# A change to a kernel

A Trainium2 kernel in raw Bass. Each change is traced through the code before it is run; then its result is given, and at the end why.

## The inputs

From the reference program:

~~~python
kernel_name = 'mk_adj_resnorm_d4_adj_r2_a528d3'
~~~

The reference program's inputs, by name, type and shape:

~~~text
x: float32 [4096, 128]
adj: float32 [4096, 4096]
L0_gnn_t: float32 [1]
L0_gnn_alpha: float32 [1]
L0_gnn_W: float32 [128, 128]
L0_gnn_b: float32 [128]
L1_gnn_kernel: float32 [128, 128]
L1_gnn_bias: float32 [128]
L2_gnn_t: float32 []
L2_gnn_alpha: float32 []
L2_gnn_beta: float32 []
L3_gnn_Wq: float32 [128, 128]
L3_gnn_bq: float32 [128]
L3_gnn_Wk: float32 [128, 128]
L3_gnn_bk: float32 [128]
L3_gnn_Wv: float32 [128, 128]
L3_gnn_bv: float32 [128]
L3_gnn_Ws: float32 [128, 128]
L3_gnn_bs: float32 [128]
L3_gnn_Wb: float32 [384, 1]
~~~

## The kernel

This version passes the check below. Parts that the changes do not touch are left out, as marked.

~~~python
from contextlib import ExitStack
import concourse.bass as bass
from concourse import mybir
F32 = mybir.dt.float32
F32R = mybir.dt.float32r
BF16 = mybir.dt.bfloat16
ALU = mybir.AluOpType
ACT = mybir.ActivationFunctionType
AX = mybir.AxisListType
P = 128
N = 4096
D = 128
NT = N // P
CW = 512
NC = N // CW
CT = CW // P
GROUPS = 4
GT = NT // GROUPS
HW = 256
HC = N // HW
HT = HW // P
QW = 1024
NQ = N // QW
HEADS, C = 4, 32
EPS = 1e-5
MASKED = -1.0e30
FLOOR = -1.0e29
def wait(eng, sem, value):
    if isinstance(value, int) and value <= 0:
        return
    eng.wait_ge(sem, value)
def apart(eng, passed):
    eng.sem_inc(passed, 1)
class Chain:
    def __init__(self, eng, sem, per):
        self.eng, self.sem, self.per = eng, sem, per
    def round(self, j):
        self.base, self.k = self.per * j, 0
    def add(self, ins):
        ins.then_inc(self.sem, 1)
        self.k += 1
    def sync(self):
        self.eng.wait_ge(self.sem, self.base + self.k)
    def link(self, ins):
        self.add(ins)
        self.sync()
    def done(self):
        assert self.k == self.per, (self.k, self.per)
def lagged(eng, n, lag, body):
    for j in range(2):
        body(j, j)
    with eng.Fori(1, n // 2) as t:
        for b in range(2):
            body(2 * t + b, b)
    for j in range(n, n + lag):
        body(j, j % 2)
def inside(j, n):
    return not isinstance(j, int) or 0 <= j < n
def graph_layers(nc, a):
    ctx = ExitStack()
    with ctx:
        def sem(name):
            return ctx.enter_context(nc.semaphore(name))
        def sb(name, shape, dt=F32, at=ctx):
            return at.enter_context(nc.sbuf_tensor(name, shape, dt))
        def ps(name, shape):
            return ctx.enter_context(nc.psum_tensor(name, shape, F32))
        pair = [ps(f"pair{k}", [P, QW]) for k in range(2)]
        turned = [ps(f"turned{k}", [P, CW]) for k in range(3)]
        sums = ps("sums", [P, CW])
        banks = [pair[0][:, 0:CW], pair[0][:, CW:QW], pair[1][:, 0:CW], pair[1][:, CW:QW]]
        xa = sb("xa", [P, N])
        xb = sb("xb", [P, N])
        ident = sb("ident", [P, P])
        stack = sb("stack", [P, C])
        ones = sb("ones", [P, 1])
        w0 = sb("w0", [D, D])
        w1 = sb("w1", [D, D])
        bias0 = sb("bias0", [P, D])
        bias1 = sb("bias1", [P, D])
        wq = sb("wq", [D, D])
        wk = sb("wk", [D, HEADS, 4, C])
        bq = sb("bq", [P, 1])
        bk = sb("bk", [P, HEADS])
        wv = sb("wv", [D, D])
        ws = sb("ws", [D, D])
        bias_v = sb("bias_v", [P, D])
        bias_s = sb("bias_s", [P, D])
        gate_w = sb("gate_w", [P, 3 * D])
# ... lines 90 to 92 left out
        alpha0, alpha2, beta2 = scal[:, 0:1], scal[:, 1:2], scal[:, 2:3]
        keep0, sig_e, sig_d, sig2, negsig2 = (scal[:, k:k + 1] for k in range(3, 8))
# ... lines 95 to 102 left out
        rest_dram = nc.dram_tensor("rest_dram", (2, HC, P, HW), F32, kind="Internal").ap()
        q_dram = nc.dram_tensor("q_dram", (2, HEADS * C, N), F32, kind="Internal").ap()
# ... lines 105 to 109 left out
        keep_xt = sb("keep_xt", [D, N], F32, l01)
        part = [sb(f"part{b}", [P, GROUPS, CW], F32, l01) for b in range(2)]
# ... lines 112 to 124 left out
        mix = [sb(f"mix{k}", [P, 2, HW], F32, l2) for k in range(4)]
        st_hi = [sb(f"st_hi{b}", [D, HW], F32R, l2) for b in range(2)]
        st_lo = [sb(f"st_lo{b}", [D, HW], F32R, l2) for b in range(2)]
        agg2 = sb("agg2", [D, HW], F32, l2)
        lin2 = sb("lin2", [P, HW], F32, l2)
# ... lines 130 to 164 left out
        dots = sb("dots", [P, 5, HT], F32, l3)
        l3.close()
        x_loaded = [sem(f"x_loaded{g}") for g in range(GROUPS)]
        consts_in = sem("consts_in")
        N_CONST = 22
        passed_dve, passed_pool, passed_sp = (sem(f"passed_{e}") for e in ("dve", "pool", "sp"))
        setup_dve = sem("setup_dve")
        setup_act = sem("setup_act")
        setup_pool = sem("setup_pool")
        keep_ready = sem("keep_ready")
        cols_in = [sem(f"cols_in{g}") for g in range(GROUPS)]
        agg_mm = [sem(f"agg_mm{l}") for l in range(2)]
        part_done = sem("part_done")
        agg_out = [sem(f"agg_out{l}") for l in range(2)]
        lin_mm = [sem(f"lin_mm{l}") for l in range(2)]
        lin_chain = [sem(f"lin_chain{l}") for l in range(2)]
        rstd_pool = [sem(f"rstd_pool{l}") for l in range(4)]
# ... lines 182 to 200 left out
        agg2_out = sem("agg2_out")
        nat2 = sem("nat2")
        fin2 = sem("fin2")
# ... lines 204 to 241 left out
        FIN2 = 7
        FIN3 = 8
        PPA, PPD = 5, 7
        PPM = 7
        UNITS = HT * NQ
        LAG2 = UNITS + 3
        STEPS = HEADS * HT
        QUADS = NT // 4
# ... lines 250 to 260 left out
        def tile(jj, s):
            return not isinstance(jj, int) or 0 <= STEPS * jj + s < STEPS * HC
        def order(jj, s, q):
            if s < 0:
                jj, s = jj - 1, s + STEPS
            who, k = take[s, q]
            return who, (n_act if who == "act" else n_dve) * jj + k
        def used(jj, s, q):
            if s < 0:
                jj, s = jj - 1, s + STEPS
            na = max(k for (t, r), (w, k) in take.items() if w == "act" and (t, r) <= (s, q))
            nd = [k for (t, r), (w, k) in take.items() if w == "dve" and (t, r) <= (s, q)]
            return n_act * jj + na + 1, n_dve * jj + (max(nd) + 1 if nd else 0)
        def projections_over(eng):
            for b in range(2):
                eng.wait_ge(q_saved[b], 16 * NC // 2)
                eng.wait_ge(skip_saved[b], 16 * 2 * NC // 2)
        def one(ap):
            return ap.rearrange("o p n -> (o p) n")
        block = ctx.enter_context(nc.Block())
        @block.sync
        def _(sp):
            def load(dst, src):
                sp.dma_start(dst, src).then_inc(consts_in, 16)
            def load_cols(j, g):
                src = a_cols[bass.ds(2 * j, 2), :, g * GT:(g + 1) * GT, :].rearrange("h p m n -> p h m n")
                sp.dma_start(cols[g][:, :, :, :], src).then_inc(cols_in[g], 16)
            for g in range(GROUPS):
                m = slice(g * GT * D, (g + 1) * GT * D)
                src = a["x"].rearrange("(t p) d -> p t d", p=P)[:, g * GT:(g + 1) * GT, :]
                sp.dma_start(xa[:, m].rearrange("p (t d) -> p t d", d=D), src).then_inc(x_loaded[g], 16)
                load_cols(0, g)
                if g == 0:
                    load(ident[:, :], a["ident"])
                    load(w0[:, :], a["w0_t"])
                    load(bias0[:, :], a["b0"].partition_broadcast(P))
                    for t, name in ((alpha0, "alpha0"), (alpha2, "alpha2"), (beta2, "beta2")):
                        load(t, a[name].partition_broadcast(P))
            load(keep_xt[:, :], a["x_t"])
            for t, name in ((stack, "stack"), (w1, "w1"), (wv, "wv"), (ws, "ws"), (wq, "wq"),
                            (bq, "bq"), (bk, "bk")):
                load(t[:, :], a[name])
            for h in range(HEADS):
                load(wk[:, h, :, :], a["wk"][:, C * h:C * h + C].rearrange("d (o c) -> d o c", o=1)
                     .broadcast_to([D, 4, C]))
            for t, name in ((bias1, "b1"), (bias_v, "bv"), (bias_s, "bs")):
                load(t[:, :], a[name].partition_broadcast(P))
            load(gate_w[:, :], a["wb"].partition_broadcast(P))
            for l in range(2):
                if l == 1:
                    for g in range(GROUPS):
                        sp.wait_ge(agg_mm[0], GROUPS * (NC - 1) + g + 1)
                        sp.wait_ge(part_done, GROUPS * (NC - 1) + g + 1)
                        load_cols(0, g)
                with sp.Fori(1, NC) as j:
                    for g in range(GROUPS):
                        sp.wait_ge(agg_mm[l], GROUPS * (j - 1) + g + 1)
                        if l == 0:
                            sp.wait_ge(part_done, GROUPS * (j - 1) + g + 1)
                        load_cols(j, g)
            def load_rows2(jj, i):
                src = one(a_rows[bass.ds(HT * jj + i, 1), :, :])
                sp.dma_start(rows2[i][:, :], src).then_inc(rows2_in[i], 16)
            def body2(jj, b):
                for u in range(UNITS):
                    if u == 0 and inside(jj, HC):
                        wait(sp, sc2_out, UNITS * jj)
                        load_rows2(jj, 1)
                    if u == NQ and inside(jj, HC) and not (isinstance(jj, int) and jj == HC - 1):
                        wait(sp, sc2_out, UNITS * jj + NQ)
                        load_rows2(jj + 1, 0)
                    if inside(jj - 1, HC):
                        n = UNITS * (jj - 1) + u
                        wait(sp, mix_done, 2 * (n - 3))
                        src = a_cols[bass.ds(jj - 1, 1), :, 4 * u:4 * u + 4, :].rearrange("o p m n -> (o p) m n")
                        sp.dma_start(cols2[u % 4][:, :, :], src).then_inc(cols2_in[u % 4], 16)
# ... lines 337 to 345 left out
            def load_q(jj, h):
                src = q_dram[:, C * h:C * h + C, bass.ds(HW * jj, HW)]
                for pair_ in range(2):
                    dst = qs[h][2 * C * pair_:2 * C * pair_ + 2 * C, :].bitcast(F32)
                    sp.dma_start(dst, src).then_inc(q_in[h], 16)
            def load_rows3(jj, n):
                i, k = n // NQ, n % NQ
                src = one(a_rows[bass.ds(HT * jj + i, 1), :, QW * k:QW * k + QW])
                sp.dma_start(rows3[k % 2][:, :], src).then_inc(rows3_in[k % 2], 16)
            def load_rest(jj):
                src = rest_dram[:, bass.ds(jj, 1), :, :].rearrange("w o p n -> (o p) w n")
                sp.dma_start(rest_in[:, :, :], src).then_inc(rest_loaded, 16)
# ... lines 358 to 372 left out
            def step3(jj):
                for h, quarters in enumerate(((0, 1, 2, 3), (4, 5), (6, 7), ())):
                    if not (isinstance(jj, int) and jj == HC - 1):
                        for n in quarters:
                            sp.wait_ge(mask_done, HT * NQ * (jj + 1) + n - 1)
                            load_rows3(jj + 1, n)
                        sp.wait_ge(sc3_mm, NQ * (STEPS * jj + HT * (h + 1)))
                        load_q(jj + 1, h)
                    if h == 1 and not (isinstance(jj, int) and jj == 0):
                        sp.wait_ge(diff_pool, 2 * jj)
                        apart(sp, passed_sp)
                        sp.wait_ge(dots_done, 4 * jj)
                        apart(sp, passed_sp)
                        load_rest(jj)
# ... lines 387 to 391 left out
        def _(pe):
            for l in range(2):
                x_in, w = (xa, w0) if l == 0 else (xb, w1)
                def body(j, b, l=l, x_in=x_in, w=w):
                    def aggregate(groups):
                        if not inside(j, NC):
                            return
                        for g in groups:
                            if g == 0:
                                wait(pe, agg_out[l], j - 1)
                            pe.wait_ge(cols_in[g], 16 * (j + 1 + NC * l))
                            if isinstance(j, int) and j == 0:
                                if l == 0:
                                    pe.wait_ge(x_loaded[g], 16)
                                else:
                                    pe.wait_ge(lin_chain[0], CHAIN01[0] * (g + 1) * GT // CT)
                            for m in range(GT):
                                t = g * GT + m
                                mm = pe.matmul(pair[b][:, 0:CW].rearrange("p (h n) -> p h n", h=2),
                                               x_in[:, t * D:(t + 1) * D], cols[g][:, :, m, :],
                                               start=(t == 0), stop=(t == NT - 1))
                            mm.then_inc(agg_mm[l], 1)
                    aggregate((0,))
                    if inside(j - 1, NC):
                        o = 1 - b
                        if isinstance(j, int) and j == 1 and l == 0:
                            pe.wait_ge(consts_in, 16 * N_CONST)
                            pe.wait_ge(setup_pool, 2)
                        pe.wait_ge(agg_out[l], j)
                        wait(pe, lin_chain[l], CHAIN01[l] * (j - 2))
                        for i in range(CT):
                            mm = pe.matmul(turned[o][:, i * P:(i + 1) * P], agg[o][:, i * P:(i + 1) * P], w[:, :],
                                           start=True, stop=True)
                        if l == 0:
                            pe.wait_ge(part_done, GROUPS * j)
                            if inside(j - 2, NC):
                                pe.wait_ge(lin_chain[0], CHAIN01[0] * (j - 2) + 2)
                            for i in range(CT):
                                for g in range(GROUPS):
                                    mm = pe.matmul(sums[:, i:i + 1], part[o][:, g, i * P:(i + 1) * P], ones[:, :],
                                                   start=(g == 0), stop=(g == GROUPS - 1))
                        mm.then_inc(lin_mm[l], 1)
                    aggregate(range(1, GROUPS))
                    if l == 1 and inside(j - 1, NC):
                        pe.wait_ge(xn_done, CT * j)
                        wait(pe, lo_done, j - 1)
                        for i in range(CT):
                            mm = pe.transpose(turned[2][:, i * P:(i + 1) * P], xn[:, i * P:(i + 1) * P], ident[:, :])
                        mm.then_inc(xn_turn, 1)
                lagged(pe, NC, 1, body)
            def turn(r, slot, v, s):
                wait(pe, mix_done, r - 1)
                for m in range(2):
                    t = 4 * v + 2 * s + m
                    for i in range(HT):
                        mm = pe.transpose(turned[slot][:, m * HW + i * P:m * HW + (i + 1) * P],
                                          prob[turn.b][i][:, t * P:(t + 1) * P], ident[:, :])
                mm.then_inc(turn2, 1)
            def mix_product(r, v, s):
                pe.wait_ge(mix_done, r + 1)
                for m in range(2):
                    t = 4 * v + 2 * s + m
                    mm = pe.matmul(sums[:, 0:HW], xa[:, t * D:(t + 1) * D], mix[(2 * v + s) % 4][:, m, :],
                                   start=(t == 0), stop=(t == NT - 1))
                mm.then_inc(mix_mm, 1)
            def body2(jj, b):
                for u in range(UNITS):
                    i, k = divmod(u, NQ)
                    tau = UNITS * jj + u
                    v = (u - LAG2) % UNITS
                    c = jj + (u - LAG2) // UNITS
                    r = 2 * (tau - LAG2)
                    def scores(half_):
                        if not inside(jj, HC):
                            return
                        if half_ == 0:
                            if u == 0:
                                pe.wait_ge(st_done, 2 * (jj + 1))
                            wait(pe, sc2_out, tau - 1)
                        m = slice(k * QW + half_ * CW, k * QW + (half_ + 1) * CW)
                        o = pair[k % 2][:, half_ * CW:(half_ + 1) * CW]
                        rows = slice(i * P, (i + 1) * P)
                        pe.matmul(o, st_hi[b][:, rows], xn_hi[:, m], start=True, stop=False)
                        pe.matmul(o, st_lo[b][:, rows], xn_hi[:, m], start=False, stop=False)
                        mm = pe.matmul(o, st_hi[b][:, rows], xn_lo[:, m], start=False, stop=True)
                        if half_ == 1:
                            mm.then_inc(sc2_mm, 1)
                    turn.b = (b + (u - LAG2) // UNITS) % 2
                    scores(0)
                    if inside(c, HC):
                        if v == 0:
                            pe.wait_ge(scaled2, HT * (c + 1))
                        turn(r, 0, v, 0)
                    if inside(c - (v == 0), HC):
                        mix_product(r - 1, (v - 1) % UNITS, 1)
                    scores(1)
                    if inside(c, HC):
                        turn(r + 1, 1, v, 1)
                        if v == 0:
                            wait(pe, agg2_out, c)
                        mix_product(r, v, 0)
                    if u == 5 and inside(jj - 2, HC):
                        pe.wait_ge(agg2_out, jj - 1)
                        wait(pe, fin2, FIN2 * (jj - 2))
                        for i2 in range(HT):
                            mm = pe.transpose(turned[2][:, i2 * P:(i2 + 1) * P], agg2[:, i2 * P:(i2 + 1) * P], ident[:, :])
                        mm.then_inc(nat2, 1)
            pe.wait_ge(lo_done, NC)
            pe.wait_ge(hi_done, NC)
# ... lines 501 to 566 left out
            def head_natural(jj, g):
                gg = HEADS * jj + g
                pe.wait_ge(headt_out, gg + 1)
                for i in range(HT):
                    mm = pe.matmul(sums[:, C * i:C * i + C], headt[:, i * P:(i + 1) * P], stack[:, :],
                                   start=True, stop=True)
                mm.then_inc(head_nat, 1)
            def step3(jj, s):
                h, i = divmod(s, HT)
                def scores(k):
                    if tile(jj, s):
                        scores3(jj, h, i, k)
                def turns(lag, quads):
                    if tile(jj, s - lag):
                        turns3(jj, s - lag, quads)
                def products(lag, quads):
                    if tile(jj, HT * (h - lag)):
                        values(jj, h - lag, quads)
                scores(0)
                turns(2, (3,))
                if i == 1:
                    products(1, (0, 1))
                turns(2, (4,))
                if i == 0:
                    products(2, (6,))
                turns(2, (5,))
                scores(1)
                if i == 0:
                    products(2, (7,))
                if i == 1:
                    products(1, (2,))
                turns(2, (6,))
                scores(2)
                if i == 1:
                    products(1, (3,))
                turns(2, (7,))
                turns(1, (0,))
                scores(3)
                turns(1, (2, 1))
                if i == 0 and tile(jj, HT * (h - 2)):
                    head_natural(jj, h - 2)
                if i == 1:
                    products(1, (4, 5))
# ... lines 610 to 617 left out
                step3(HC, s)
        @block.scalar
        def _(act):
            act.wait_ge(consts_in, 16 * N_CONST)
            act.activation(sig_e, alpha2, ACT.Exp, scale=-1.0).then_inc(setup_act, 1)
            def body1(j, b):
                if inside(j - 1, NC):
                    act.wait_ge(lin_chain[1], CHAIN01[1] * j)
                    wait(act, rn_pool, 2 * (j - 1))
                    for i in range(CT):
                        act.activation(sq[:, i * P:(i + 1) * P], xa[:, bass.ds(CW * (j - 1) + i * P, P)],
                                       ACT.Square, accum_out=ssq[:, 0, i:i + 1]).then_inc(sq_done, 1)
                if inside(j, NC):
                    act.wait_ge(agg_mm[1], GROUPS * (j + 1))
                    wait(act, lin_mm[1], j - 1)
                    act.copy(agg[b][:, :], pair[b][:, 0:CW]).then_inc(agg_out[1], 1)
                if inside(j - 1, NC):
                    act.wait_ge(xn_turn, j)
                    act.copy(xn_hi[:, bass.ds(CW * (j - 1), CW)], turned[2][:, :]).then_inc(hi_done, 1)
            lagged(act, NC, 1, body1)
            def exp_scale(jj, b, i):
                n = HT * jj + i
                act.wait_ge(max2, n + 1)
                act.activation(prob[b][i][:, :], prob[b][i][:, :], ACT.Exp, bias=negmax2[:, i:i + 1],
                               accum_out=den2[:, i:i + 1]).then_inc(exp2, 1)
                act.wait_ge(exp2, n + 1)
                act.wait_ge(nrm_chain, 3 * (n + 1))
                act.activation(prob[b][i][:, :], prob[b][i][:, :], ACT.Copy,
                               scale=nrm2[:, 2, i:i + 1]).then_inc(scaled2, 1)
            def body2(jj, b):
                if inside(jj - 1, HC):
                    exp_scale(jj - 1, 1 - b, 1)
                if inside(jj - 2, HC):
                    act.wait_ge(mix_mm, 2 * UNITS * (jj - 1))
                    wait(act, nat2, jj - 2)
                    act.copy(agg2[:, :], sums[:, 0:HW]).then_inc(agg2_out, 1)
                if inside(jj, HC):
                    exp_scale(jj, b, 0)
            lagged(act, HC, 2, body2)
            act.wait_ge(x3_done, HC)
            def project(j, b):
                if inside(j, NC):
                    wait(act, x3_turn, j - 1)
                    act.copy(x3c[b][:, :], xb[:, bass.ds(CW * j, CW)]).then_inc(x3c_done, 1)
                if inside(j, NC):
                    act.wait_ge(x3_turn, j + 1)
                    wait(act, pp_mm, PPM * (j - 1))
                    act.copy(x3t[b][:, :], sums[:, :]).then_inc(x3t_done, 1)
                if inside(j - 1, NC):
                    c = 1 - b
# ... lines 668 to 675 left out
            def exps(jj, s, half_):
                sg = STEPS * jj + s
                h, i = divmod(s % STEPS, HT)
                if half_ == 0:
                    act.wait_ge(max3, sg + 1)
                m = slice(half_ * N // 2, (half_ + 1) * N // 2)
                act.activation(score[s % 2][:, m], score[s % 2][:, m], ACT.Exp, bias=negmax3[:, s % 2:s % 2 + 1],
                               accum_out=den3[:, h, half_, i:i + 1]).then_inc(exp3, 1)
            def out_of_psum(jj, s, quads):
                for q in quads:
                    who, n = order(jj, s, q)
                    if who == "act":
                        act.wait_ge(turn_a, n + 1)
                        i = s % HT
                        act.copy(probt[:, 4 * q:4 * q + 4, i * P:(i + 1) * P],
                                 turned[take[s % STEPS, q][1] % 2][:, :].rearrange("p (m n) -> p m n", m=4))\
                            .then_inc(ev_a, 1)
            def step3(jj, s):
                h, i = divmod(s, HT)
                if tile(jj, s - 1):
                    exps(jj, s - 1, 0)
                if i == 0 and tile(jj, HT * (h - 2)):
                    gg = HEADS * jj + h - 2
                    act.wait_ge(pv_mm, gg + 1)
                    wait(act, head_nat, gg)
                    act.copy(headt[:, :], sums[:, 0:HW]).then_inc(headt_out, 1)
                if tile(jj, s - 2):
                    out_of_psum(jj, s - 2, range(4, QUADS))
                if tile(jj, s - 1):
                    exps(jj, s - 1, 1)
                    out_of_psum(jj, s - 1, range(4))
                if s == 4 and tile(jj, -1):
                    act.wait_ge(dots_done, 4 * jj)
                    act.activation(dots[:, 2, :], dots[:, 1, :], ACT.Exp, scale=-1.0).then_inc(gate_act, 1)
            for s in range(STEPS):
                if s == 1:
                    projections_over(act)
                step3(0, s)
            with act.Fori(1, HC) as jj:
                for s in range(STEPS):
# ... lines 716 to 719 left out
        def _(pool):
            pool.memset(ones[:, :], 1.0).then_inc(setup_pool, 1)
            pool.memset(half[:, :], -0.5).then_inc(setup_pool, 1)
            pool.wait_ge(setup_pool, 2)
            def inverse_root(out, tmp, in_, least, op, n, sem_, count):
                apart(pool, passed_pool)
                pool.tensor_scalar(tmp, in_, least, None, op).then_inc(sem_, 1)
                pool.wait_ge(sem_, count + 1)
                pool.tensor_tensor(out, tmp, half[:, 0:1].to_broadcast([P, n]), ALU.pow).then_inc(sem_, 1)
            for l in range(2):
                def body(j, b, l=l):
                    if inside(j - 1, NC):
                        pool.wait_ge(lin_chain[l], CHAIN01[l] * j - 4)
                        inverse_root(rstd[:, :], var_e[:, :], mv[:, :, 1], EPS, ALU.add, CT, rstd_pool[l], 2 * (j - 1))
                        if l == 1:
                            pool.wait_ge(sq_done, CT * j)
                            inverse_root(ssq[:, 2, :], ssq[:, 1, :], ssq[:, 0, :], 1e-16, ALU.max, CT, rn_pool, 2 * (j - 1))
                lagged(pool, NC, 1, body)
                if l == 0:
                    pool.wait_ge(lin_chain[0], CHAIN01[0] * NC)
                    inverse_root(dis[:, :], dis_t[:, :], rowsum[:, :], 1.0, ALU.max, NT, dis_done, 0)
            pool.wait_ge(lo_done, 1)
            pool.wait_ge(hi_done, 1)
            def body2(jj, b):
                if inside(jj, HC):
                    wait(pool, sc2_mm, UNITS * (jj - 1))
                    pool.tensor_copy(st_hi[b][:, :], xn_hi[:, bass.ds(HW * jj, HW)].bitcast(F32)).then_inc(st_done, 1)
                    pool.tensor_copy(st_lo[b][:, :], xn_lo[:, bass.ds(HW * jj, HW)].bitcast(F32)).then_inc(st_done, 1)
                if inside(jj - 2, HC):
                    pool.wait_ge(fin2, FIN2 * (jj - 1))
                    inverse_root(rstd[:, 0:HT], var_e[:, 0:HT], mv[:, 0:HT, 1], EPS, ALU.add, HT, rstd_pool[2], 2 * (jj - 2))
            lagged(pool, HC, 2, body2)
            def store(j, b):
                pool.wait_ge(pp_dve, PPD * j + 3)
                for c in range(2):
                    dst = one(rest_dram[0, bass.ds(2 * j + c, 1), :, :])
                    pool.dma_start(dst, skip_out[b][:, c * HW:(c + 1) * HW]).then_inc(skip_saved[b], 16)
                pool.dma_start(q_dram[:, :, bass.ds(CW * j, CW)].rearrange("w p n -> p w n"),
                               q_out[b][:, :, :].bitcast(F32)).then_inc(q_saved[b], 16)
# ... lines 759 to 766 left out
            def residual3(jj):
                pool.wait_ge(att_done, HEADS * HT * (jj + 1))
                pool.wait_ge(rest_loaded, 16 * (jj + 1))
                wait(pool, fin3, FIN3 * jj)
                pool.tensor_tensor(diff[:, :], skip_in, att[:, :], ALU.subtract).then_inc(diff_pool, 1)
                pool.tensor_tensor(base[:, :], att[:, :], x3_in, ALU.add).then_inc(diff_pool, 1)
# ... lines 773 to 784 left out
            def step3(jj, b):
                last = isinstance(jj, int) and jj >= HC - 1
                first = isinstance(jj, int) and jj == 0
                if not last:
                    masks3(jj + 1, 1 - b, range(0, 3))
                if not first:
                    residual3(jj - 1)
                if not last:
                    masks3(jj + 1, 1 - b, range(3, 6))
                if not first:
                    finish3(jj - 1)
                if not last:
                    masks3(jj + 1, 1 - b, range(6, HT * NQ))
# ... lines 798 to 809 left out
            pool.wait_ge(stored, 16 * HC)
        @block.vector
        def _(dve):
            def setup():
                dve.wait_ge(consts_in, 16 * N_CONST)
                for g in range(GROUPS):
                    dve.wait_ge(x_loaded[g], 16)
                dve.tensor_scalar(keep0, alpha0, -1.0, 1.0, ALU.mult, ALU.add).then_inc(setup_dve, 1)
                dve.wait_ge(setup_dve, 1)
                dve.tensor_scalar(keep_xt[:, :], keep_xt[:, :], keep0, None, ALU.mult).then_inc(setup_dve, 1)
                dve.tensor_tensor(gate_out[:, :], gate_w[:, 0:D], gate_w[:, 2 * D:3 * D], ALU.add).then_inc(setup_dve, 1)
                dve.tensor_tensor(gate_skip[:, :], gate_w[:, D:2 * D], gate_w[:, 2 * D:3 * D], ALU.subtract).then_inc(setup_dve, 1)
                dve.wait_ge(setup_act, 1)
                dve.tensor_scalar(sig_d, sig_e, 1.0, None, ALU.add).then_inc(setup_dve, 1)
                dve.wait_ge(setup_dve, 5)
                dve.reciprocal(sig2, sig_d).then_inc(setup_dve, 1)
                dve.wait_ge(setup_dve, 6)
                dve.tensor_scalar(negsig2, sig2, -1.0, None, ALU.mult).then_inc(setup_dve, 1)
                dve.wait_ge(setup_dve, 7)
            for l in range(2):
                x_res, x_out = (xa, xb) if l == 0 else (xb, xa)
                chain = Chain(dve, lin_chain[l], CHAIN01[l])
                def body(j, b, l=l, x_res=x_res, x_out=x_out, chain=chain):
                    def row_sums(groups):
                        if l == 0 and inside(j, NC):
                            for g in groups:
                                if g == 0:
                                    wait(dve, lin_mm[0], j - 1)
                                dve.wait_ge(cols_in[g], 16 * (j + 1))
                                dve.tensor_reduce(part[b][:, g, :].rearrange("p (h n) -> p h n", h=2),
                                                  cols[g][:, :, :, :].rearrange("p h m n -> p h n m"),
                                                  AX.X, ALU.add).then_inc(part_done, 1)
                    row_sums(range(2))
                    if inside(j - 1, NC):
# ... lines 844 to 877 left out
                        if l == 1:
# ... lines 879 to 881 left out
                            for i in range(CT):
                                dve.tensor_scalar(xn[:, i * P:(i + 1) * P], xa[:, bass.ds(CW * (j - 1) + i * P, P)],
                                                  ssq[:, 2, i:i + 1], None, ALU.mult).then_inc(xn_done, 1)
                    row_sums(range(2, GROUPS))
                    if l == 0 and isinstance(j, int) and j == 0:
                        setup()
                    if l == 0 and inside(j, NC):
                        dve.wait_ge(agg_mm[0], GROUPS * (j + 1))
                        dve.scalar_tensor_tensor(agg[b][:, :], pair[b][:, 0:CW], alpha0,
                                                 keep_xt[:, bass.ds(CW * j, CW)], ALU.mult, ALU.add)\
                            .then_inc(agg_out[0], 1)
# ... lines 893 to 919 left out
            def body2(jj, b):
                for u in range(UNITS):
                    i, k = divmod(u, NQ)
                    tau = UNITS * jj + u
                    v = (u - LAG2) % UNITS
                    c = jj + (u - LAG2) // UNITS
                    r = 2 * (tau - LAG2)
                    if inside(c, HC):
                        mix_tiles(r, 0, v, 0, c)
                    if u == 1 and inside(jj - 1, HC):
                        norm2(jj - 1, 1)
                    if u == 5 and inside(jj, HC):
                        norm2(jj, 0)
                    if inside(jj, HC):
                        dve.wait_ge(sc2_mm, tau + 1)
                        if k == 0:
                            dve.wait_ge(rows2_in[i], 16 * (jj + 1))
                        wait(dve, turn2, 2 * UNITS * (jj - 2) + 4 * k + 4)
                        apart(dve, passed_dve)
                        m = slice(k * QW, (k + 1) * QW)
                        dve.tensor_tensor_reduce(prob[b][i][:, m], pair[k % 2][:, :], rows2[i][:, m], beta2, -3.0e38,
                                                 ALU.mult, ALU.max, qmax2[:, i, k:k + 1]).then_inc(sc2_out, 1)
                        if k == NQ - 1:
                            dve.wait_ge(sc2_out, tau + 1)
                            dve.tensor_reduce(negmax2[:, i:i + 1], qmax2[:, i, :], AX.X, ALU.max, negate=True)\
                                .then_inc(max2, 1)
                    if inside(c, HC):
                        mix_tiles(r + 1, 1, v, 1, c)
                    if u == 6 and inside(jj - 2, HC):
                        fin.round(jj - 2)
                        dve.wait_ge(nat2, jj - 1)
                        for i2 in range(HT):
                            fin.add(dve.tensor_scalar(lin2[:, i2 * P:(i2 + 1) * P], turned[2][:, i2 * P:(i2 + 1) * P],
                                                      dis[:, bass.ds(HT * (jj - 2) + i2, 1)], None, ALU.mult))
                        fin.sync()
                        fin.link(dve.scalar_tensor_tensor(res2[:, :], xa[:, bass.ds(HW * (jj - 2), HW)], negsig2,
                                                          lin2[:, :], ALU.mult, ALU.add))
                        for i2 in range(HT):
                            fin.add(dve.bn_stats(stats[:, i2, :], res2[:, i2 * P:(i2 + 1) * P]))
                        fin.sync()
                        apart(dve, passed_dve)
                        for i2 in range(HT):
                            fin.add(dve.bn_aggr(mv[:, i2, :], stats[:, i2, :]))
                        fin.done()
                    if u == 7 and inside(jj - 2, HC):
                        dve.wait_ge(fin2, FIN2 * (jj - 1))
                        dve.wait_ge(rstd_pool[2], 2 * (jj - 1))
                        for i2 in range(HT):
                            ins = dve.tensor_scalar(xb[:, bass.ds(HW * (jj - 2) + i2 * P, P)],
                                                    res2[:, i2 * P:(i2 + 1) * P], mv[:, i2, 0:1], rstd[:, i2:i2 + 1],
                                                    ALU.subtract, ALU.mult)
                        ins.then_inc(x3_done, 1)
# ... lines 972 to 1009 left out
            def out_of_psum(jj, s, q):
                if (s % STEPS, q) in take and take[s % STEPS, q][0] == "dve":
                    _, n = order(jj, s, q)
                    i = s % HT
                    dve.wait_ge(turn_d, n + 1)
                    dve.tensor_copy(probt[:, 4 * q:4 * q + 4, i * P:(i + 1) * P],
                                    turned[2][:, :].rearrange("p (m n) -> p m n", m=4)).then_inc(ev_d, 1)
            def step3(jj, b, s):
                h, i = divmod(s, HT)
                live = tile(jj, s)
                def out(lag, q):
                    if tile(jj, s - lag):
                        out_of_psum(jj, s - lag, q)
                group = i == 0 and tile(jj, HT * (h - 2))
                gg, hd = HEADS * jj + h - 2, (h - 2) % HEADS
# ... lines 1025 to 1082 left out
                    fin.done()
            for jj in range(2):
                for s in range(STEPS):
                    if (jj, s) == (0, 1):
                        projections_over(dve)
                    step3(jj, jj, s)
            with dve.Fori(1, HC // 2) as t:
                for b in range(2):
# ... lines 1091 to 1095 left out
_OUT = (N, D)
def kernel(**inputs):
# ... lines 1098 to 1102 left out
    arrays = {
# ... lines 1104 to 1111 left out
        "bq": f["L3_gnn_bq"].reshape(P, 1), "bk": np.tile(f["L3_gnn_bk"].reshape(HEADS, C).T, (4, 1)),
# ... lines 1113 to 1117 left out
        "stack": np.tile(np.eye(C, dtype=np.float32), (4, 1)),
# ... lines 1119 to 1121 left out
    args = {k: nc.dram_tensor(f"in_{k}", v.shape, mybir.dt.from_np(v.dtype), kind="ExternalInput").ap()
            for k, v in arrays.items()}
    args["out"] = nc.dram_tensor("out_x", _OUT, F32, kind="ExternalOutput").ap()
# ... lines 1125 to 1128 left out
~~~

## The check

Each version is built for the chip and then run in the instruction-level simulator with its race detector on. The run must end, and the outputs must be finite and agree with the reference within bounds. A version can fail by a data race, a semaphore race, a deadlock, NaN or inf, wrong values, a read of memory that it has not written, or a refusal by the build. The simulator fills memory that was never written with NaN and refuses most reads of bytes that still belong to an earlier tile.

## Change 1, to the kernel above

~~~diff
--- before.py
+++ after.py
@@ -68,6 +68,7 @@
         pair = [ps(f"pair{k}", [P, QW]) for k in range(2)]
         turned = [ps(f"turned{k}", [P, CW]) for k in range(3)]
         sums = ps("sums", [P, CW])
+        mix_sums = [sums, turned[2]]
         banks = [pair[0][:, 0:CW], pair[0][:, CW:QW], pair[1][:, 0:CW], pair[1][:, CW:QW]]
         xa = sb("xa", [P, N])
         xb = sb("xb", [P, N])
@@ -165,8 +166,12 @@
         dots = sb("dots", [P, 5, HT], F32, l3)
         l3.close()
         x_loaded = [sem(f"x_loaded{g}") for g in range(GROUPS)]
-        consts_in = sem("consts_in")
-        N_CONST = 22
+        early_in = sem("early_in")
+        N_EARLY = 3
+        alpha0_in = sem("alpha0_in")
+        late_in = sem("late_in")
+        N_LATE = 17
+        keep_in = sem("keep_in")
         passed_dve, passed_pool, passed_sp = (sem(f"passed_{e}") for e in ("dve", "pool", "sp"))
         setup_dve = sem("setup_dve")
         setup_act = sem("setup_act")
@@ -175,6 +180,7 @@
         cols_in = [sem(f"cols_in{g}") for g in range(GROUPS)]
         agg_mm = [sem(f"agg_mm{l}") for l in range(2)]
         part_done = sem("part_done")
+        part_added = sem("part_added")
         agg_out = [sem(f"agg_out{l}") for l in range(2)]
         lin_mm = [sem(f"lin_mm{l}") for l in range(2)]
         lin_chain = [sem(f"lin_chain{l}") for l in range(2)]
@@ -280,39 +286,47 @@
         block = ctx.enter_context(nc.Block())
         @block.sync
         def _(sp):
-            def load(dst, src):
-                sp.dma_start(dst, src).then_inc(consts_in, 16)
+            def load_early(dst, src):
+                sp.dma_start(dst, src).then_inc(early_in, 16)
+            def load_late(dst, src):
+                sp.dma_start(dst, src).then_inc(late_in, 16)
             def load_cols(j, g):
                 src = a_cols[bass.ds(2 * j, 2), :, g * GT:(g + 1) * GT, :].rearrange("h p m n -> p h m n")
                 sp.dma_start(cols[g][:, :, :, :], src).then_inc(cols_in[g], 16)
+            def load_keep(j):
+                m = bass.ds(CW * j, CW)
+                sp.dma_start(keep_xt[:, m], a["x_t"][:, m]).then_inc(keep_in, 16)
+            sp.dma_start(alpha0, a["alpha0"].partition_broadcast(P)).then_inc(alpha0_in, 16)
             for g in range(GROUPS):
                 m = slice(g * GT * D, (g + 1) * GT * D)
                 src = a["x"].rearrange("(t p) d -> p t d", p=P)[:, g * GT:(g + 1) * GT, :]
                 sp.dma_start(xa[:, m].rearrange("p (t d) -> p t d", d=D), src).then_inc(x_loaded[g], 16)
                 load_cols(0, g)
-                if g == 0:
-                    load(ident[:, :], a["ident"])
-                    load(w0[:, :], a["w0_t"])
-                    load(bias0[:, :], a["b0"].partition_broadcast(P))
-                    for t, name in ((alpha0, "alpha0"), (alpha2, "alpha2"), (beta2, "beta2")):
-                        load(t, a[name].partition_broadcast(P))
-            load(keep_xt[:, :], a["x_t"])
-            for t, name in ((stack, "stack"), (w1, "w1"), (wv, "wv"), (ws, "ws"), (wq, "wq"),
-                            (bq, "bq"), (bk, "bk")):
-                load(t[:, :], a[name])
-            for h in range(HEADS):
-                load(wk[:, h, :, :], a["wk"][:, C * h:C * h + C].rearrange("d (o c) -> d o c", o=1)
-                     .broadcast_to([D, 4, C]))
-            for t, name in ((bias1, "b1"), (bias_v, "bv"), (bias_s, "bs")):
-                load(t[:, :], a[name].partition_broadcast(P))
-            load(gate_w[:, :], a["wb"].partition_broadcast(P))
+            load_keep(0)
+            load_early(ident[:, :], a["ident"])
+            load_early(w0[:, :], a["w0_t"])
+            load_early(bias0[:, :], a["b0"].partition_broadcast(P))
             for l in range(2):
                 if l == 1:
+                    for t, name in ((stack, "stack"), (w1, "w1"), (wv, "wv"), (ws, "ws"), (wq, "wq"),
+                                    (bq, "bq"), (bk, "bk")):
+                        load_late(t[:, :], a[name])
+                    for h in range(HEADS):
+                        load_late(wk[:, h, :, :], a["wk"][:, C * h:C * h + C].rearrange("d (o c) -> d o c", o=1)
+                                  .broadcast_to([D, 4, C]))
+                    for t, name in ((bias1, "b1"), (bias_v, "bv"), (bias_s, "bs")):
+                        load_late(t[:, :], a[name].partition_broadcast(P))
+                    load_late(gate_w[:, :], a["wb"].partition_broadcast(P))
+                    for t, name in ((alpha2, "alpha2"), (beta2, "beta2")):
+                        load_late(t, a[name].partition_broadcast(P))
                     for g in range(GROUPS):
                         sp.wait_ge(agg_mm[0], GROUPS * (NC - 1) + g + 1)
                         sp.wait_ge(part_done, GROUPS * (NC - 1) + g + 1)
                         load_cols(0, g)
                 with sp.Fori(1, NC) as j:
+                    if l == 0:
+                        sp.wait_ge(keep_ready, j)
+                        load_keep(j)
                     for g in range(GROUPS):
                         sp.wait_ge(agg_mm[l], GROUPS * (j - 1) + g + 1)
                         if l == 0:
@@ -414,22 +428,24 @@
                     aggregate((0,))
                     if inside(j - 1, NC):
                         o = 1 - b
-                        if isinstance(j, int) and j == 1 and l == 0:
-                            pe.wait_ge(consts_in, 16 * N_CONST)
-                            pe.wait_ge(setup_pool, 2)
+                        if isinstance(j, int) and j == 1:
+                            if l == 0:
+                                pe.wait_ge(early_in, 16 * N_EARLY)
+                                pe.wait_ge(setup_pool, 2)
+                            else:
+                                pe.wait_ge(late_in, 16 * N_LATE)
                         pe.wait_ge(agg_out[l], j)
                         wait(pe, lin_chain[l], CHAIN01[l] * (j - 2))
                         for i in range(CT):
                             mm = pe.matmul(turned[o][:, i * P:(i + 1) * P], agg[o][:, i * P:(i + 1) * P], w[:, :],
                                            start=True, stop=True)
                         if l == 0:
-                            pe.wait_ge(part_done, GROUPS * j)
+                            pe.wait_ge(part_added, (GROUPS - 1) * j)
                             if inside(j - 2, NC):
                                 pe.wait_ge(lin_chain[0], CHAIN01[0] * (j - 2) + 2)
                             for i in range(CT):
-                                for g in range(GROUPS):
-                                    mm = pe.matmul(sums[:, i:i + 1], part[o][:, g, i * P:(i + 1) * P], ones[:, :],
-                                                   start=(g == 0), stop=(g == GROUPS - 1))
+                                mm = pe.matmul(sums[:, i:i + 1], part[o][:, 0, i * P:(i + 1) * P], ones[:, :],
+                                               start=True, stop=True)
                         mm.then_inc(lin_mm[l], 1)
                     aggregate(range(1, GROUPS))
                     if l == 1 and inside(j - 1, NC):
@@ -447,11 +463,11 @@
                         mm = pe.transpose(turned[slot][:, m * HW + i * P:m * HW + (i + 1) * P],
                                           prob[turn.b][i][:, t * P:(t + 1) * P], ident[:, :])
                 mm.then_inc(turn2, 1)
-            def mix_product(r, v, s):
+            def mix_product(r, v, s, b):
                 pe.wait_ge(mix_done, r + 1)
                 for m in range(2):
                     t = 4 * v + 2 * s + m
-                    mm = pe.matmul(sums[:, 0:HW], xa[:, t * D:(t + 1) * D], mix[(2 * v + s) % 4][:, m, :],
+                    mm = pe.matmul(mix_sums[b][:, 0:HW], xa[:, t * D:(t + 1) * D], mix[(2 * v + s) % 4][:, m, :],
                                    start=(t == 0), stop=(t == NT - 1))
                 mm.then_inc(mix_mm, 1)
             def body2(jj, b):
@@ -482,19 +498,20 @@
                         if v == 0:
                             pe.wait_ge(scaled2, HT * (c + 1))
                         turn(r, 0, v, 0)
-                    if inside(c - (v == 0), HC):
-                        mix_product(r - 1, (v - 1) % UNITS, 1)
+                    before = inside(c - (v == 0), HC)
+                    if before:
+                        if v == 1:
+                            wait(pe, fin2, FIN2 * (c - 1))
+                        mix_product(r - 2, (v - 1) % UNITS, 0, (turn.b + (v == 0)) % 2)
                     scores(1)
                     if inside(c, HC):
                         turn(r + 1, 1, v, 1)
-                        if v == 0:
-                            wait(pe, agg2_out, c)
-                        mix_product(r, v, 0)
+                    if before:
+                        mix_product(r - 1, (v - 1) % UNITS, 1, (turn.b + (v == 0)) % 2)
                     if u == 5 and inside(jj - 2, HC):
                         pe.wait_ge(agg2_out, jj - 1)
-                        wait(pe, fin2, FIN2 * (jj - 2))
                         for i2 in range(HT):
-                            mm = pe.transpose(turned[2][:, i2 * P:(i2 + 1) * P], agg2[:, i2 * P:(i2 + 1) * P], ident[:, :])
+                            mm = pe.transpose(mix_sums[b][:, i2 * P:(i2 + 1) * P], agg2[:, i2 * P:(i2 + 1) * P], ident[:, :])
                         mm.then_inc(nat2, 1)
             pe.wait_ge(lo_done, NC)
             pe.wait_ge(hi_done, NC)
@@ -618,7 +635,14 @@
                 step3(HC, s)
         @block.scalar
         def _(act):
-            act.wait_ge(consts_in, 16 * N_CONST)
+            def body0(j, b):
+                act.wait_ge(keep_in, 16 * (j + 1))
+                if isinstance(j, int) and j == 0:
+                    act.wait_ge(setup_dve, 1)
+                m = bass.ds(CW * j, CW)
+                act.activation(keep_xt[:, m], keep_xt[:, m], ACT.Copy, scale=keep0).then_inc(keep_ready, 1)
+            lagged(act, NC, 0, body0)
+            act.wait_ge(late_in, 16 * N_LATE)
             act.activation(sig_e, alpha2, ACT.Exp, scale=-1.0).then_inc(setup_act, 1)
             def body1(j, b):
                 if inside(j - 1, NC):
@@ -650,7 +674,7 @@
                 if inside(jj - 2, HC):
                     act.wait_ge(mix_mm, 2 * UNITS * (jj - 1))
                     wait(act, nat2, jj - 2)
-                    act.copy(agg2[:, :], sums[:, 0:HW]).then_inc(agg2_out, 1)
+                    act.copy(agg2[:, :], mix_sums[b][:, 0:HW]).then_inc(agg2_out, 1)
                 if inside(jj, HC):
                     exp_scale(jj, b, 0)
             lagged(act, HC, 2, body2)
@@ -703,13 +727,13 @@
                     out_of_psum(jj, s - 2, range(4, QUADS))
                 if tile(jj, s - 1):
                     exps(jj, s - 1, 1)
+                    if isinstance(jj, int) and (jj, s) == (0, 1):
+                        projections_over(act)
                     out_of_psum(jj, s - 1, range(4))
                 if s == 4 and tile(jj, -1):
                     act.wait_ge(dots_done, 4 * jj)
                     act.activation(dots[:, 2, :], dots[:, 1, :], ACT.Exp, scale=-1.0).then_inc(gate_act, 1)
             for s in range(STEPS):
-                if s == 1:
-                    projections_over(act)
                 step3(0, s)
             with act.Fori(1, HC) as jj:
                 for s in range(STEPS):
@@ -728,12 +752,22 @@
                 pool.tensor_tensor(out, tmp, half[:, 0:1].to_broadcast([P, n]), ALU.pow).then_inc(sem_, 1)
             for l in range(2):
                 def body(j, b, l=l):
+                    def add_sums(groups):
+                        if l == 0 and inside(j, NC):
+                            for g in groups:
+                                pool.wait_ge(part_done, GROUPS * j + g + 1)
+                                if g > 1:
+                                    pool.wait_ge(part_added, (GROUPS - 1) * j + g - 1)
+                                pool.tensor_tensor(part[b][:, 0, :], part[b][:, 0, :], part[b][:, g, :], ALU.add)\
+                                    .then_inc(part_added, 1)
+                    add_sums((1,))
                     if inside(j - 1, NC):
                         pool.wait_ge(lin_chain[l], CHAIN01[l] * j - 4)
                         inverse_root(rstd[:, :], var_e[:, :], mv[:, :, 1], EPS, ALU.add, CT, rstd_pool[l], 2 * (j - 1))
                         if l == 1:
                             pool.wait_ge(sq_done, CT * j)
                             inverse_root(ssq[:, 2, :], ssq[:, 1, :], ssq[:, 0, :], 1e-16, ALU.max, CT, rn_pool, 2 * (j - 1))
+                    add_sums((2, 3))
                 lagged(pool, NC, 1, body)
                 if l == 0:
                     pool.wait_ge(lin_chain[0], CHAIN01[0] * NC)
@@ -810,22 +844,19 @@
             pool.wait_ge(stored, 16 * HC)
         @block.vector
         def _(dve):
+            dve.wait_ge(alpha0_in, 16)
+            dve.tensor_scalar(keep0, alpha0, -1.0, 1.0, ALU.mult, ALU.add).then_inc(setup_dve, 1)
             def setup():
-                dve.wait_ge(consts_in, 16 * N_CONST)
-                for g in range(GROUPS):
-                    dve.wait_ge(x_loaded[g], 16)
-                dve.tensor_scalar(keep0, alpha0, -1.0, 1.0, ALU.mult, ALU.add).then_inc(setup_dve, 1)
-                dve.wait_ge(setup_dve, 1)
-                dve.tensor_scalar(keep_xt[:, :], keep_xt[:, :], keep0, None, ALU.mult).then_inc(setup_dve, 1)
+                dve.wait_ge(late_in, 16 * N_LATE)
                 dve.tensor_tensor(gate_out[:, :], gate_w[:, 0:D], gate_w[:, 2 * D:3 * D], ALU.add).then_inc(setup_dve, 1)
                 dve.tensor_tensor(gate_skip[:, :], gate_w[:, D:2 * D], gate_w[:, 2 * D:3 * D], ALU.subtract).then_inc(setup_dve, 1)
                 dve.wait_ge(setup_act, 1)
                 dve.tensor_scalar(sig_d, sig_e, 1.0, None, ALU.add).then_inc(setup_dve, 1)
+                dve.wait_ge(setup_dve, 4)
+                dve.reciprocal(sig2, sig_d).then_inc(setup_dve, 1)
                 dve.wait_ge(setup_dve, 5)
-                dve.reciprocal(sig2, sig_d).then_inc(setup_dve, 1)
+                dve.tensor_scalar(negsig2, sig2, -1.0, None, ALU.mult).then_inc(setup_dve, 1)
                 dve.wait_ge(setup_dve, 6)
-                dve.tensor_scalar(negsig2, sig2, -1.0, None, ALU.mult).then_inc(setup_dve, 1)
-                dve.wait_ge(setup_dve, 7)
             for l in range(2):
                 x_res, x_out = (xa, xb) if l == 0 else (xb, xa)
                 chain = Chain(dve, lin_chain[l], CHAIN01[l])
@@ -883,9 +914,16 @@
                                 dve.tensor_scalar(xn[:, i * P:(i + 1) * P], xa[:, bass.ds(CW * (j - 1) + i * P, P)],
                                                   ssq[:, 2, i:i + 1], None, ALU.mult).then_inc(xn_done, 1)
                     row_sums(range(2, GROUPS))
-                    if l == 0 and isinstance(j, int) and j == 0:
-                        setup()
+                    if isinstance(j, int) and j == 0:
+                        if l == 0:
+                            dve.wait_ge(setup_dve, 1)
+                            dve.wait_ge(early_in, 16 * N_EARLY)
+                            for g in range(GROUPS):
+                                dve.wait_ge(x_loaded[g], 16)
+                        else:
+                            setup()
                     if l == 0 and inside(j, NC):
+                        dve.wait_ge(keep_ready, j + 1)
                         dve.wait_ge(agg_mm[0], GROUPS * (j + 1))
                         dve.scalar_tensor_tensor(agg[b][:, :], pair[b][:, 0:CW], alpha0,
                                                  keep_xt[:, bass.ds(CW * j, CW)], ALU.mult, ALU.add)\
@@ -949,7 +987,7 @@
                         fin.round(jj - 2)
                         dve.wait_ge(nat2, jj - 1)
                         for i2 in range(HT):
-                            fin.add(dve.tensor_scalar(lin2[:, i2 * P:(i2 + 1) * P], turned[2][:, i2 * P:(i2 + 1) * P],
+                            fin.add(dve.tensor_scalar(lin2[:, i2 * P:(i2 + 1) * P], mix_sums[b][:, i2 * P:(i2 + 1) * P],
                                                       dis[:, bass.ds(HT * (jj - 2) + i2, 1)], None, ALU.mult))
                         fin.sync()
                         fin.link(dve.scalar_tensor_tensor(res2[:, :], xa[:, bass.ds(HW * (jj - 2), HW)], negsig2,
@@ -1018,6 +1056,8 @@
                 h, i = divmod(s, HT)
                 live = tile(jj, s)
                 def out(lag, q):
+                    if isinstance(jj, int) and (jj, s, lag) == (0, 1, 1):
+                        projections_over(dve)
                     if tile(jj, s - lag):
                         out_of_psum(jj, s - lag, q)
                 group = i == 0 and tile(jj, HT * (h - 2))
@@ -1083,8 +1123,6 @@
                     fin.done()
             for jj in range(2):
                 for s in range(STEPS):
-                    if (jj, s) == (0, 1):
-                        projections_over(dve)
                     step3(jj, jj, s)
             with dve.Fori(1, HC // 2) as t:
                 for b in range(2):
~~~

### Trace

1. Hunks in order.
- `mix_sums = [sums, turned[2]]` names two existing PSUM banks.
- `consts_in` becomes `early_in` (3), `alpha0_in`, `late_in` (17) and `keep_in`; `part_added` is new.
- SP loads `alpha0` first, `keep_xt` in 512-column chunks, and the late constants after layer 0.
- PE waits `early_in` or `late_in`, and row sums use one matmul per 128 columns of `part[o][:, 0]`.
- PE `mix_product` runs one unit later in alternating banks, and its waits change.
- ACT scales `keep_xt`, and its agg2 copy reads `mix_sums[b]`. `projections_over(act)` moves.
- Pool adds `part` groups.
- DVE computes `keep0` first, `setup` moves to layer 1, `fin` reads `mix_sums[b]`, and `projections_over(dve)` moves.

2. Constant counts. Early: ident, w0, bias0 = 3. Late: 7 + 4 + 3 + 1 + 2 = 17. With alpha0 and the old whole `keep_xt` load that makes 22, the old `N_CONST`. Each wait asks for the full total (48, 272, 16), so DMA completion order does not matter.

3. Who reads a constant early? DVE reads `alpha0` after `wait_ge(alpha0_in, 16)`. Its layer-0 residual and bias reads follow `early_in` 48 and all `x_loaded`. PE reads `w0` at j=1 after `early_in`, and `w1` at j=1 of layer 1 after `late_in`. ACT reads `alpha2` after `late_in`. DVE reads `gate_w` inside `setup()`, after its `late_in` wait, at j=0 of layer 1, and the layer-1 bias after `setup()`. `beta2` is read later still.

4. `setup_dve` values: keep0 gives 1, gate_out 2, gate_skip 3, sig_d 4, wait 4, sig2 5, wait 5, negsig2 6, wait 6. The sequence is consistent. `setup_act` needs only `late_in`, and SP issues those loads once layer 0's loop has run, without needing DVE layer 1. No cycle.

5. `keep_xt` chunks. Chunk 0 gives keep_in 16; ACT waits 16 and `setup_dve` 1, then writes and makes keep_ready 1. SP at j=1 waits keep_ready 1 and loads chunk 1; ACT waits 32. Only one load is in flight, so could increments of two DMAs mix on `keep_in`? No: load j follows keep_ready j, which follows keep_in 16j. Middle j=4: SP waits 4, ACT waits 80, DVE waits keep_ready 5. Last j=7: 7, 128, 8. `lagged(act, 8, 0, ...)` has two leading trips, Fori 1..3 and an empty tail, thus 0..7. ACT depends on no DVE work beyond keep0, so SP's extra wait blocks nothing. Copy with a [P,1] scale is a form already used on `prob`. The name `keep_ready` existed; no printed line used it.

6. Row sums. DVE writes group g of chunk j and makes part_done 4j+g+1. Pool g=1 waits 4j+2, so groups 0 and 1 are landed. g=2 waits 4j+3 and part_added 3j+1; g=3 waits 4j+4 and 3j+2. Each in-place read follows its predecessor's completion. PE waits 3j for chunk j-1, all three adds: j=1 waits 3, j=5 waits 15, j=8 waits 24.

7. Can DVE overwrite `part[b]` while Pool reads it? DVE at chunk j waits lin_mm[0] ≥ j-1. That increment follows PE's reading of chunk j-2, which waited `part_added` 3(j-1). Pool's reads are therefore behind it by that line. Operands are SBUF fp32, legal for Pool. The sum order changes only at fp32 rounding. Four single matmuls with start in one bank clear bits only and accumulate nothing afterwards, so earlier columns keep their data, as the Trainium skill's PSUM page states for `first_mm`.

8. Pool deadlock? Pool body j: add 1 (DVE `row_sums(range(2))` of j), then lin_chain 4 short of chunk j-1, then adds 2 and 3. DVE's chain for j-1 needs lin_mm j, which needs part_added 3j, all made in Pool body j-1. The last of those needs DVE's `row_sums(range(2, GROUPS))` in its body j-1. No edge points forward.

9. Mixing schedule. LAG2 = 11. For jj=1, u=3: v=0, c=0, `before` false, turns 0 and 1 only. u=4: v=1, r=2: `mix_product(0, 0, 0, ..)` and `(1, 0, 1, ..)`. Order stays t = 0,1 then 2,3. At jj=17, u=3: v=0, c=16, `before` is inside(15), giving the final two products, total 256. Middle jj=5, u=3: c=4, v=0, products of c=3 v=7; bank index (parity 0 + 1)%2 = 1, parity of 3. Correct.

10. Bank reuse. Products of c begin at jj=c+1, u=4, after fin2 ≥ 7(c-1). Fin's count is 2+1+2+2 = 7, so this covers fin round c-2, whose first instructions read that bank. Those reads came after `nat2`, and PE's transposes came after `agg2_out`. So the `agg2_out` copy of round c-2 is implied; the removed `agg2_out` wait, for the copy of round c-1, is not needed, since that copy reads the other bank; and the removed fin2 wait at u=5 is implied. For c=0 and 1 no earlier mixing user exists; `turned[2]` was last read by the `hi`/`lo` steps, which PE waits out with `lo_done` and `hi_done` NC.

11. At jj, u=5 PE transposes into `mix_sums[b]`, parity of jj-2, while accumulation of jj-1 is in the other bank. The transpose cannot clear the open group. ACT reads `mix_sums[b]` after mix_mm ≥ 16(jj-1), exactly all products of c ≤ jj-2. DVE reads the same parity at u=6. No engine pair meets in one bank.

12. Progress. Products r-2 and r-1 need mix_done r-1 and r. DVE makes mix_done r in the preceding unit, after turns of that unit. The body of `mix_tiles` is left out; four `mix` buffers need product r-4 done before tile r, and PE issued that one a unit earlier. ACT's copy at jj needs products finished at u=3, whose `scaled2` 2jj comes from the `exp_scale` before the copy. No cycle there.

13. After phase 2, `sums` holds round 14's transposes, read by DVE. The next printed user, ACT, waits `x3_done` HC and then makes `x3c_done`; PE's projection lines are left out. Those transposes need x3c, so they fall behind every fin read.

14. `projections_over` guards tiles that Pool's DMAs still read. ACT now runs exps(0,0) before it, writing `score[0]` and `den3`, then waits before writing `probt`. DVE already wrote `score[0]` before the guard in the old code, so `score[0]` needs no guard. Whether `score[1]` or `den3` overlay `q_out`/`skip_out` lies in left-out allocation lines, and the calls of `out(1, q)` lie in the left-out `step3`. This place remains open, with no printed fault. The wait totals themselves are finite and met by Pool.

15. Weighing. Layer-0 chunking, Pool sums and the alternating banks all close by named lines. The riskiest confirmed access is the first product of c into a bank just read by `fin`, closed by `wait(pe, fin2, FIN2 * (c - 1))`. The residual risk is a race at the moved `projections_over`. The forecast is a pass.

Verdict before the run: it passes the check (chance of passing: 80 in 100).

### Result

The version passed the check.

## Why change 1 passed

A near version failed with a semaphore race:

~~~text
SemaphoreRace: SP (I-62) increments semaphore 104:early_in from 16 to 32 and is not ordered after DVE (I-5174)'s wait for it >= 16, which can be met by SP (I-52) (incremented it to 16) and also by this update: on hardware the wait may pass after either.
~~~

From that version to this one:

~~~diff
--- before.py
+++ after.py
@@ -168,5 +168,6 @@
         x_loaded = [sem(f"x_loaded{g}") for g in range(GROUPS)]
         early_in = sem("early_in")
-        N_EARLY = 4
+        N_EARLY = 3
+        alpha0_in = sem("alpha0_in")
         late_in = sem("late_in")
         N_LATE = 17
@@ -296,5 +297,5 @@
                 m = bass.ds(CW * j, CW)
                 sp.dma_start(keep_xt[:, m], a["x_t"][:, m]).then_inc(keep_in, 16)
-            load_early(alpha0, a["alpha0"].partition_broadcast(P))
+            sp.dma_start(alpha0, a["alpha0"].partition_broadcast(P)).then_inc(alpha0_in, 16)
             for g in range(GROUPS):
                 m = slice(g * GT * D, (g + 1) * GT * D)
@@ -325,4 +326,5 @@
                 with sp.Fori(1, NC) as j:
                     if l == 0:
+                        sp.wait_ge(keep_ready, j)
                         load_keep(j)
                     for g in range(GROUPS):
@@ -843,5 +845,5 @@
         @block.vector
         def _(dve):
-            dve.wait_ge(early_in, 16)
+            dve.wait_ge(alpha0_in, 16)
             dve.tensor_scalar(keep0, alpha0, -1.0, 1.0, ALU.mult, ALU.add).then_inc(setup_dve, 1)
             def setup():
~~~

The place where this version could most easily break is DVE's first wait. It needs only `alpha0`, while SP has many other loads in flight. `sp.dma_start(alpha0, ...).then_inc(alpha0_in, 16)` gives that load its own semaphore, so `dve.wait_ge(alpha0_in, 16)` can be met by nothing else.

The near version put `alpha0` on `early_in` as the first of four loads and waited `early_in` for 16. The message says SP (I-62) raises `early_in` from 16 to 32, unordered with DVE (I-5174)'s wait, which SP (I-52) can also meet. The ids map to `alpha0` for I-52 and one of the other early loads for I-62, likely.

The rule is in the message, and the Trainium skill's DMA page gives the physical reason: engines finish independently, so two DMAs in flight can together fill a partial count. The passing version waits for `early_in` only at `16 * N_EARLY` = 48, its full total.

`keep_in` carries rising waits, `16 * (j + 1)`. `sp.wait_ge(keep_ready, j)` holds load j until ACT has passed its wait for 16j and scaled the earlier chunk. The near version lacked this line too, so its chunks 0 and 1 could be in flight together, likely a second semaphore race; its message names only `early_in`, and a version that lacks this line alone is not shown.

The trace in hindsight. The forecast was right. Step 2 decided it with "Each wait asks for the full total (48, 272, 16)", and step 5 closed `keep_in`, the one new load semaphore with rising waits. Step 1 is too broad in saying that `mix_product` runs one unit later: only the `s = 0` product does, while the `s = 1` product stays in its unit and moves behind `scores(1)`. Step 9 traces the real order.

Step 12 rested partly on the left-out body of `mix_tiles`. Step 14 left the moved `projections_over` open; its remark that DVE wrote `score[0]` before the guard in the old code rests on a left-out part of `step3`. The pass settles for the checker that neither place races or deadlocks with these inputs; it does not show which left-out line protects them, and it settles nothing about the chip.

To carry over. When one load semaphore is split so that some consumers start earlier, check that each wait either asks for the full total of its semaphore or that the next DMA on it is issued only after that wait has passed or after the increments that the wait counts have arrived.
